# A change to a kernel

A Trainium2 kernel in raw Bass. Each change is traced through the code before it is run; then its result is given, and at the end why.

## The inputs

From the reference program:

~~~python
kernel_name = 'mk_perceiver_d1_seqx_r2_d1a2cd'
~~~

The reference program's inputs, by name, type and shape:

~~~text
x: float32 [8, 128, 512]
ctx_1024: float32 [8, 2048, 512]
L0_xattn_Wq: float32 [512, 512]
L0_xattn_Wk: float32 [512, 512]
L0_xattn_Wv: float32 [512, 512]
L0_xattn_Wo: float32 [512, 512]
L0_attn_key: float32 [1024, 2, 512]
L0_attn_value: float32 [1024, 2, 512]
L0_attn_in_w: float32 [1536, 512]
L0_attn_in_b: float32 [1536]
L0_attn_out_w: float32 [512, 512]
L0_attn_out_b: float32 [512]
L0_ffn_router_w: float32 [8, 512]
L0_ffn_w1: float32 [8, 512, 2048]
L0_ffn_w2: float32 [8, 2048, 512]
~~~

## The kernel

This version passes the check below. Parts that the changes do not touch are left out, as marked.

~~~python
import concourse.bass as bass
from concourse import mybir
from contextlib import ExitStack
from math import sqrt
f32 = mybir.dt.float32
f16 = mybir.dt.float16
bf16 = mybir.dt.bfloat16
i32 = mybir.dt.int32
u32 = mybir.dt.uint32
ALU = mybir.AluOpType
ACT = mybir.ActivationFunctionType
AX = mybir.AxisListType
P = 128
B, T, D = 8, 128, 512
S = 2048
H, HD = 16, 32
EC = D // P
# ... lines 18 to 22 left out
WSCALE = 1024.0
EPS = 1e-5
QMAX, QFLOOR = 127.0, 1e-8
ROUND = 1.5 * 2.0 ** 23
# ... lines 27 to 31 left out
class Steps:
    def __init__(self, eng, sem, base=0):
        self.eng, self.sem, self.base, self.n = eng, sem, base, 0
    def did(self, instruction):
        instruction.then_inc(self.sem, 1)
        self.n += 1
    def wait(self):
        self.eng.wait_ge(self.sem, self.base + self.n)
# ... lines 40 to 43 left out
    for sem, value in waits:
        eng.wait_ge(sem, value)
def cross_attention(nc, x, ctxT, wqT, wkT, wvT, woT, wiT, qoT, weights_q, wmax, wscale, x1, x1_stats, ident, ident16, ones, ones16):
    SLOTS = 4
    with ExitStack() as c:
        def sb(name, shape, dt):
            return c.enter_context(nc.sbuf_tensor(name, shape, dt))
        def sem(name):
            return c.enter_context(nc.semaphore(name))
        stage = sb("stage", [P, SLOTS, 2, 512], f32)
        ctx_hi = sb("ctx_hi", [P, KB, EC, 512], f16)
        ctx_lo = sb("ctx_lo", [P, KB, EC, 512], f16)
        w_hi = sb("w_hi", [P, 3, EC, D], f16)
        w_lo = sb("w_lo", [P, 3, EC, D], f16)
# ... lines 58 to 76 left out
        st = sb("st", [P, B, 6], f32)
        mv = sb("mv", [P, B, 2], f32)
# ... lines 79 to 89 left out
        po = c.enter_context(nc.psum_tensor("po", [P, 512], f32))
# ... lines 91 to 96 left out
        stage_in = [sem(f"stage_in{i}") for i in range(SLOTS)]
        stage_hi = sem("stage_hi")
        stage_lo = sem("stage_lo")
# ... lines 100 to 103 left out
        xt_ready = sem("xt_ready")
# ... lines 105 to 176 left out
        with nc.Block() as block:
# ... lines 178 to 301 left out
            def _(act):
# ... lines 303 to 321 left out
                def split_k(b, g, kb):
# ... lines 323 to 326 left out
                    act.activation(k_hi[:, 512 * kb:512 * kb + 512], proj[where % 2][:, :], ACT.Copy,
                                   scale=1.0 / WSCALE).then_inc(proj_act, 1)
# ... lines 329 to 356 left out
                def split_q(b):
# ... lines 358 to 362 left out
                    act.activation(q_hi[:, :, :], misc[:, :].rearrange("p (g t) -> p g t", g=G), ACT.Copy,
                                   scale=1.0 / WSCALE).then_inc(q_split_hi, 1)
# ... lines 365 to 431 left out
            def _(dve):
# ... lines 433 to 528 left out
                def body(b, last, steps):
                    first = first_batch(b)
# ... lines 531 to 614 left out
            def _(pe):
# ... lines 616 to 625 left out
                def project_v(b, half, piece, term):
# ... lines 627 to 637 left out
                    x_part, w_part = mm_terms(ctx_hi, ctx_lo, w_hi, w_lo)[term]
# ... lines 639 to 643 left out
                def project_k(b, g, kb, term):
# ... lines 645 to 649 left out
                    w_part, x_part = mm_terms(w_hi, w_lo, ctx_hi, ctx_lo)[term]
# ... lines 651 to 782 left out
                def body(b, last):
                    first = first_batch(b)
# ... lines 785 to 865 left out
E_, F = 8, 2048
TOPK = 2
CAP = int(1.25 * B * T * TOPK / E_) + 1
FQ = F // 512
CT = -(-CAP // P)
TB = -(-CAP // HD)
PAD = HD * TB - CAP
NST = 4
ORDER = [("a", 0), ("a", 1), ("b", 0), ("a", 2), ("b", 1), ("a", 3), ("b", 2), ("b", 3)]
SLOT = {item: s for s, item in enumerate(ORDER)}
ROWS = [min(P, CAP - P * i) for i in range(CT)]
EARLY = 4
# ... lines 878 to 885 left out
def split_high(act, stage, stage_in, w_hi, stage_hi, e, s):
    act.wait_ge(stage_in[s % NST], 16 * (2 * e + s // NST + 1))
    act.activation(w_hi[:, s], stage[:, s % NST], ACT.Copy, scale=WSCALE).then_inc(stage_hi, 1)
def split_low(dve, stage, w_hi, w_lo, stage_hi, stage_lo, e, s):
    dve.wait_ge(stage_hi, 8 * e + s + 1)
    dve.scalar_tensor_tensor(w_lo[:, s], stage[:, s % NST], WSCALE, w_hi[:, s],
                             ALU.mult, ALU.subtract).then_inc(stage_lo, 1)
def quantised_self_attention(nc, weights_q, wscale, in_b, out_b, w1, w2, stage, stage_in, x1, x1_stats, ident, ident16):
# ... lines 894 to 900 stand in the diff
        def sem(name):
            return c.enter_context(nc.semaphore(name))
        wi_q = sb("wi_q", [P, 3, EC, D], f16)
        qo_q = sb("qo_q", [P, EC, D], f16)
        bqk = sb("bqk", [P, 2 * EC], f32)
        bv = sb("bv", [P, D], f32)
        bo = sb("bo_sb", [P, D], f32)
# ... lines 908 to 918 left out
        pick = sb("pick", [P, 2, P], f16)
# ... lines 920 to 926 left out
        mv = sb("mv2", [P, B, 2], f32)
# ... lines 928 to 931 left out
        tile_max = sb("tile_max", [P, 3, B], f32)
        part = sb("part", [P, 4], f32)
        wide = sb("wide", [P, 3, P], f32)
        amount = sb("amount", [P, 1], f32)
        scale = {n: sb(f"scale_{n}", [P, 1], f32) for n in ("x", "q", "qx", "xq", "h", "how", "y")}
        inv = {n: sb(f"inv_{n}", [P, 1], f32) for n in ("x", "q", "h", "y")}
        heads = qk[:, 0:EC, :]
        y = qk[:, EC:2 * EC, :].rearrange("p c (a d) -> p (c a) d", d=D)
        h_int = q_int
        pa = c.enter_context(nc.psum_tensor("pa", [P, 4, 512], f32))
# ... lines 942 to 948 left out
        xt_ready, xt_hi_ready, xt_lo_ready = sem("xt_ready2"), sem("xt_hi_ready2"), sem("xt_lo_ready2")
# ... lines 950 to 962 left out
        head_copied, head_ready = sem("head_copied"), sem("head_ready")
# ... lines 964 to 969 stand in the diff
            return a[:, :, T * t:T * t + T]
        def in_groups(a, s):
            half = a.rearrange("p (n g) -> p g n", g=B)
            return half[:, 4 * (s % 2):4 * (s % 2) + 4, :]
# ... lines 974 to 978 left out
        def of_tile(a, t):
            return a[:, :, T * t:T * t + T]
        with nc.Block() as block:
            @block.sync
            def _(sp):
                sp.dma_start(wi_q[:, :, :, :], weights_q[:, 0:3, :, :]).then_inc(wi_in, 16)
                sp.dma_start(bqk[:, :], in_b[0:2 * D].rearrange("(c p) -> p c", p=P), allow_slow_non_contiguous=True).then_inc(bias_in, 16)
                sp.dma_start(bv[:, :], in_b[2 * D:3 * D].rearrange("(a d) -> a d", a=1).to_broadcast([P, D])).then_inc(bias_in, 16)
# ... lines 987 to 991 left out
            def _(gp):
# ... lines 993 to 1016 left out
                for t in range(B):
                    if t >= 2:
                        gp.wait_ge(xt_ready, t - 1)
                    gp.tensor_scalar(xn[:, t % 2, :], x1[:, t, :], rs[:, t:t + 1], shift[:, t:t + 1],
                                     ALU.mult, ALU.add).then_inc(xn_ready, 1)
                make_constants()
                gp.wait_ge(x_scaled, 1)
                for g in range(B):
# ... lines 1025 to 1030 stand in the diff
                act.activation(std[:, :], var[:, :], ACT.Sqrt).then_inc(std_ready, 1)
                for t in range(B):
                    act.wait_ge(xt_ready, t + 1)
# ... lines 1034 to 1037 left out
                for f in range(G):
                    q_f = qk[:, f, :]
                    act.activation(q_f, q_f, ACT.Identity, bias=up, scale=inv["x"][:, :]).then_inc(q_step, 1)
# ... lines 1041 to 1043 left out
                    act.activation(q_f, q_f, ACT.Identity, bias=up, scale=scale["xq"][:, :]).then_inc(q_step, 1)
# ... lines 1045 to 1047 left out
                def copy_heads(s):
                    act.wait_ge(pv_done, s + 1)
                    act.activation(in_groups(heads[:, s // 2, :], s), whole(pb[:, s % 2, :]), ACT.Copy, scale=scale["x"][:, :]).then_inc(head_copied, 1)
                for s in range(NS):
# ... lines 1052 to 1054 left out
                    act.activation(probs[:, s % 2], pa[:, :, :], ACT.Exp, scale=scale["qx"][:, :]).then_inc(e_ready, 1)
                    if s:
# ... lines 1057 to 1071 stand in the diff
                steps = Steps(dve, v_step)
                rounds = [0]
                def do(instruction):
                    steps.did(instruction)
                    steps.wait()
                def across_partitions(n):
                    dve.tensor_copy(wide[:, 0:n, :], part[:, 0:n].unsqueeze(2).to_broadcast([P, n, P])).then_inc(wide_ready, 1)
# ... lines 1079 to 1084 left out
                def absmax(out, in_, axes=AX.X):
                    steps.did(dve.tensor_reduce(out, in_, axes, ALU.max, apply_absolute_value=True))
# ... lines 1087 to 1170 left out
                steps.wait()
                do(dve.tensor_reduce(part[:, 0:1], tile_max[:, 0, :], AX.X, ALU.max))
                across_partitions(1)
# ... lines 1174 to 1198 stand in the diff
                def transpose_wide(n):
                    rounds[0] += 1
                    pe.wait_ge(wide_ready, rounds[0])
                    for i in range(n):
                        last = pe.transpose(pt[0][:, P * i:P * i + P], wide[:, i, :], ident[:, :])
                    last.then_inc(wide_t, 1)
                def transpose_xn(t):
# ... lines 1206 to 1210 left out
                    last.then_inc(xt_ready, 1)
# ... lines 1212 to 1314 left out
                pe.transpose(pt[0][:, 0:P], mx[:, :, :, :].rearrange("p j s i -> p (j s i)"), ident[:, :]).then_inc(m_turned, 1)
# ... lines 1316 to 1322 left out
                        widen(s - 1)
                widen(NS - 1)
# ... lines 1325 to 1339 stand in the diff
        def sb(name, shape, dt):
            return c.enter_context(nc.sbuf_tensor(name, shape, dt))
        def sem(name):
            return c.enter_context(nc.semaphore(name))
        rw = sb("rw", [P, EC, HD], f32)
        fold = sb("fold", [P, E_], f32)
# ... lines 1346 to 1352 stand in the diff
        rs = sb("rs3", [P, B], f32)
        upper = sb("upper", [P, P], f16)
        ones_sq = sb("ones_sq", [P, P], f16)
        expert_i = sb("expert_i", [P, E_], i32)
        expert_f = sb("expert_f", [P, E_], f32)
        logits = sb("logits", [P, B, E_], f32)
# ... lines 1359 to 1362 left out
        both = sb("both", [P, B, E_], f16)
        before = sb("before", [P, B, E_], f16)
        rank_e = sb("rank_e", [P, B, E_], f32)
# ... lines 1366 to 1386 left out
        whose = sb("whose", [P, CT, 2], f32)
        whose_i = sb("whose_i", [P, CT], i32)
        final = sb("final", [P, CT, D], f32)
        ph = [c.enter_context(nc.psum_tensor(f"ph{i}", [P, 512], f32)) for i in range(2)]
        po = [c.enter_context(nc.psum_tensor(f"po3_{i}", [P, 512], f32)) for i in range(EC)]
        pt = [c.enter_context(nc.psum_tensor(f"ptx{i}", [P, 512], f32)) for i in range(2)]
        turned = [pt[0], pt[1], ph[0]]
        pick = h_lo
        place_i = hf[:, 0, :].bitcast(i32)
        zeros = final[:, 0, :]
        xt = xg[:, 0:2 * EC, :].rearrange("p (a c) t -> p a c t", c=EC)
        shares = o_sb[:, 0:B, :]
# ... lines 1399 to 1405 stand in the diff
        a_ready = sem("a_ready")
        a_done = sem("a_done")
        h_step, h_ready = sem("h_step"), sem("h_ready")
# ... lines 1409 to 1411 left out
        o_stored = sem("o_stored")
        whose_in, whose_ready = sem("whose_in"), sem("whose_ready")
# ... lines 1414 to 1420 stand in the diff
        share_read = sem("share_read")
        rw_in, zeroed, filled = sem("rw_in"), sem("zeroed3"), sem("filled")
        made = sem("made3")
        v_step = sem("v_step3")
        var_ready, std_ready = sem("var_ready3"), sem("std_ready3")
        xn_ready, turned_ready, xt_read, logit_ready = (sem(n) for n in ("xn_ready3", "xt_ready3", "xt_read3", "logit_ready"))
        xn_hi_ready, picked = sem("xn_hi_ready"), sem("picked")
# ... lines 1428 to 1436 left out
        with nc.Block() as block:
# ... lines 1438 to 1462 left out
            def _(gp):
# ... lines 1464 to 1503 left out
                gp.memset(final[:, :, :], 0.0).then_inc(whose_set, 1)
                gp.memset(whose[:, :, :], DROPPED).then_inc(whose_set, 1)
                for t in range(B):
                    gp.indirect_dma_start(last_rows, bass.IndirectOffsetOnAxis(ap=last_i[:, t:t + 1], axis=0),
                                          last_row[:, t, :], None, bounds_check=CAP - 1, oob_is_err=False).then_inc(sent, 16)
                gp.wait_ge(sent, 16 * B * (TOPK + 1))
                gp.wait_ge(whose_set, 2)
                for i in range(CT):
                    gp.dma_start(whose[0:ROWS[i], i, :], last_rows[P * i:P * i + ROWS[i], :]).then_inc(whose_in, 16)
                with nc.Fori(1, E_ - 1, engines=(mybir.EngineType.Pool,), hint_back_edge=True) as e:
                    body(e)
                gp.wait_ge(o_stored, 16 * EC * (E_ - 1))
                for t in range(B):
                    for k in range(TOPK):
                        gp.indirect_dma_start(pair[:, t, k, :], None, obuf,
                                              bass.IndirectOffsetOnAxis(ap=slot_i[:, k, t:t + 1], axis=0)).then_inc(got[t // 4], 16)
# ... lines 1520 to 1532 stand in the diff
                def split(e, s):
                    if not (isinstance(e, int) and e == 0):
                        wait_used(act, e, s)
                    split_high(act, stage, stage_in, w_hi, stage_hi, e, s)
                def silu(e, q, chunks=range(4)):
                    for f in chunks:
                        n = 16 * e + 4 * q + f
                        act.wait_ge(a_ready, n + 1)
                        if not (isinstance(e, int) and e == 0 and q == 0 and f < 2):
                            act.wait_ge(h_ready, n - 1)
                        act.activation(hf[:, f % 2, :], ph[f % 2][:, 0:CAP], ACT.Silu, scale=1.0 / WSCALE).then_inc(a_done, 1)
                def split_x(e, chunks):
                    for i in chunks:
                        act.wait_ge(xt_ready, EC * e + i + 1)
                        rows = po[i] if isinstance(e, int) and e == 0 else turned_x[:, i, :]
# ... lines 1548 to 1553 stand in the diff
                        split(e + 1, 0)
                        split(e + 1, 1)
                    silu(e, 2)
                    if not last:
                        split(e + 1, 2)
                    silu(e, 3)
                    if not last:
# ... lines 1561 to 1573 stand in the diff
                    act.wait_ge(turned_ready, t + 1)
                    if t >= 2:
                        act.wait_ge(share_ready, t - 1)
                    act.activation(xt[:, t % 2], pt[t % 2][:, :].rearrange("p (c t) -> p c t", c=EC), ACT.Copy).then_inc(xt_read, 1)
# ... lines 1578 to 1587 stand in the diff
                silu(0, 1)
                split(0, 5)
                split(0, 6)
                silu(0, 2)
                split(0, 7)
# ... lines 1593 to 1601 stand in the diff
            @block.vector
            def _(dve):
                def split(e, s):
                    split_low(dve, stage, w_hi, w_lo, stage_hi, stage_lo, e, s)
                def split_h(e, q, chunks=range(4)):
                    if 0 in chunks and not (isinstance(e, int) and e == 0 and q < 2):
                        dve.wait_ge(b_done, 4 * e + q - 1)
                    for f in chunks:
                        n = 16 * e + 4 * q + f
                        at = 4 * (q % 2) + f
                        dve.wait_ge(a_done, n + 1)
                        dve.tensor_copy(h_hi[:, at, :], hf[:, f % 2, :]).then_inc(h_step, 1)
                        dve.wait_ge(h_step, n + 1)
                        dve.tensor_tensor(h_lo[:, at, :], hf[:, f % 2, :], h_hi[:, at, :], ALU.subtract).then_inc(h_ready, 1)
                def split_x(e, chunks):
                    for i in chunks:
                        if isinstance(e, int) and e == 0:
                            dve.wait_ge(xt_ready, i + 1)
                            dve.tensor_copy(xt_lo[:, i, :], low[i][:, 0:CAP]).then_inc(xt_lo_ready, 1)
                            continue
                        dve.wait_ge(xt_hi_ready, EC * e + i + 1)
                        dve.tensor_tensor(xt_lo[:, i, :], turned_x[:, i, 0:CAP], xt_hi[:, i, :], ALU.subtract).then_inc(xt_lo_ready, 1)
# ... lines 1624 to 1628 left out
                def turn_out(e):
# ... lines 1630 to 1632 left out
                    for i in range(EC):
                        dve.transpose(o_sb[:, :, HD * i:HD * i + HD],
                                      po[i][:, 0:HD * TB].rearrange("p (b t) -> p b t", t=HD)).then_inc(ot_ready, 1)
                def read_columns(e):
                    for i in range(EC):
                        dve.wait_ge(b_done, 4 * e + 4 + i)
                        dve.tensor_scalar(ot_sb[:, i, :], po[i][:, 0:CAP], 1.0 / WSCALE, None, ALU.mult).then_inc(ot_ready, 1)
                def add_pairs(t):
                    dve.wait_ge(got[t // 4], 64 * TOPK)
                    dve.scalar_tensor_tensor(x1[:, t, :], pair[:, t, 0, :], gates[:, 0, t:t + 1], x1[:, t, :],
                                             ALU.mult, ALU.add).then_inc(step, 1)
                    dve.wait_ge(step, t + 2)
                    dve.scalar_tensor_tensor(x1[:, t, :], pair[:, t, 1, :], gates[:, 1, t:t + 1], x1[:, t, :],
# ... lines 1646 to 1653 stand in the diff
                        dve.tensor_tensor(x1[:, :, :], x1[:, :, :], xn3[:, :, :], ALU.add).then_inc(step, 1)
                        dve.wait_ge(step, 1)
                    if not last:
                        split(e + 1, 0)
# ... lines 1658 to 1669 stand in the diff
                        split_h(e, 3)
# ... lines 1671 to 1677 stand in the diff
                        turn_out(e)
                steps = Steps(dve, v_step)
                def do(instruction):
                    steps.did(instruction)
                    steps.wait()
                def send_rows(half):
                    ts = slice(TH * half, TH * half + TH)
                    for k in range(TOPK):
                        steps.did(dve.tensor_tensor(masked[:, k, ts, :], hot[:, k, ts, :], rank_e[:, ts, :], ALU.mult))
                    steps.wait()
                    do(dve.tensor_reduce(rank[:, :, ts], masked[:, :, ts, :], AX.X, ALU.add))
                    do(dve.tensor_scalar(keep[:, :, ts], rank[:, :, ts], float(CAP), None, ALU.is_lt))
                    do(dve.tensor_scalar(slot[:, :, ts], rank[:, :, ts], float(CAP - 1), None, ALU.min))
                    do(dve.scalar_tensor_tensor(slot[:, :, ts], chosen[:, :, ts], float(CAP), slot[:, :, ts], ALU.mult, ALU.add))
                    do(dve.tensor_scalar(send[:, :, ts], keep[:, :, ts], -DROPPED, DROPPED, ALU.mult, ALU.add))
                    do(dve.tensor_tensor(send[:, :, ts], send[:, :, ts], slot[:, :, ts], ALU.add))
                    dve.tensor_copy(send_i[:, :, ts], send[:, :, ts]).then_inc(send_ready, 1)
                def weigh_rows():
                    dve.wait_ge(exp_ready, 1)
                    do(dve.tensor_scalar(gates[:, 0, :], e2[:, :], 1.0, None, ALU.add))
                    do(dve.reciprocal(gates[:, 0, :], gates[:, 0, :]))
                    do(dve.tensor_tensor(gates[:, 1, :], gates[:, 0, :], e2[:, :], ALU.mult))
                    do(dve.tensor_tensor(gates[:, :, :], gates[:, :, :], keep[:, :, :], ALU.mult))
                    in_last = hot[:, :, :, E_ - 1]
                    do(dve.tensor_scalar(other[:, :, :], in_last, -1.0, 1.0, ALU.mult, ALU.add))
                    do(dve.tensor_tensor(late[:, :, :], gates[:, :, :], in_last, ALU.mult))
                    do(dve.tensor_tensor(last_row[:, :, 1], late[:, 0, :], late[:, 1, :], ALU.add))
                    dve.tensor_copy(last_row[:, :, 0], token_i[:, :])
                    do(dve.tensor_tensor(late[:, 0, :], in_last[:, 0, :], in_last[:, 1, :], ALU.add))
                    do(dve.tensor_scalar(late[:, 0, :], late[:, 0, :], -DROPPED, DROPPED, ALU.mult, ALU.add))
                    do(dve.tensor_tensor(late[:, 0, :], late[:, 0, :], rank_e[:, :, E_ - 1], ALU.add))
                    dve.tensor_copy(last_i[:, :], late[:, 0, :])
                    do(dve.tensor_tensor(slot[:, :, :], slot[:, :, :], other[:, :, :], ALU.mult))
                    dve.tensor_copy(slot_i[:, :, :], slot[:, :, :])
                    dve.scalar_tensor_tensor(gates[:, :, :], gates[:, :, :], 1.0 / WSCALE, other[:, :, :],
# ... lines 1713 to 1726 stand in the diff
                rsqrt_from_std(dve, steps, rs, std, var)
# ... lines 1728 to 1733 stand in the diff
                for t in range(B):
                    dve.wait_ge(xn_hi_ready, t + 1)
                    dve.tensor_tensor(xn_lo[:, t, :], xn3[:, t, :], xn_hi[:, t, :], ALU.subtract).then_inc(picked, 1)
                for half in range(2):
# ... lines 1738 to 1744 stand in the diff
                    for t in tiles:
                        steps.did(dve.max_index(top_i[:, t, :], top[:, t, :], logits[:, t, :]))
                    dve.tensor_tensor(gap[:, ts], top[:, ts, 1], top[:, ts, 0], ALU.subtract).then_inc(gap_ready, 1)
                    steps.wait()
                    do(dve.tensor_copy(chosen[:, :, ts].rearrange("p k t -> p t k"), top_i[:, ts, 0:TOPK]))
# ... lines 1750 to 1752 left out
                    steps.wait()
                    dve.tensor_tensor(both[:, ts, :], hot[:, 0, ts, :], hot[:, 1, ts, :], ALU.add).then_inc(both_ready, 1)
                    dve.wait_ge(both_ready, half + 1)
                    for t in tiles:
                        if t:
                            dve.tensor_tensor(before[:, t, :], before[:, t - 1, :], both[:, t - 1, :], ALU.add).then_inc(before_ready, 1)
# ... lines 1759 to 1772 stand in the diff
                split_h(0, 1)
                split(0, 3)
                split(0, 4)
                split_h(0, 2)
                split(0, 5)
# ... lines 1778 to 1800 stand in the diff
                    wait_each(pe, (stage_hi, 8 * e + s + 1), (stage_lo, 8 * e + s + 1))
                def hidden(e, q, chunks=range(4)):
                    s = SLOT["a", q]
                    if 0 in chunks:
# ... lines 1805 to 1834 left out
                def last_output(e):
                    s = SLOT["b", FQ - 1]
                    wait_split(e, s)
                    pe.wait_ge(h_ready, 16 * e + 16)
# ... lines 1839 to 1848 left out
                def turn_column(e, j):
                    if j == 0:
                        pe.wait_ge(a_done, 16 * e + 16)
                    pe.wait_ge(ot_ready, EC * e + j + 1)
                    for i in range(CT):
# ... lines 1854 to 1869 stand in the diff
                    if t >= 2:
                        pe.wait_ge(xt_read, t - 1)
                    for e in range(EC):
                        last = pe.transpose(pt[t % 2][:, P * e:P * e + P], xn3[:, t, P * e:P * e + P], ident[:, :])
                    last.then_inc(turned_ready, 1)
# ... lines 1875 to 1881 stand in the diff
                    out = pr[:, TH * E_ * half:TH * E_ * half + TH * E_]
                    pe.wait_ge(both_ready, half + 1)
                    pe.wait_ge(made, 4)
                    pe.matmul(out, upper[:, :], both[:, tiles, :].rearrange("p t e -> p (t e)"), start=True, stop=False)
                    pe.wait_ge(before_ready, TH * half + TH - 1)
# ... lines 1887 to 1889 left out
                for t in range(B):
# ... lines 1891 to 1893 left out
                    for e in range(EC):
                        last = pe.matmul(ps[t // TH][HD * e:HD * e + HD, T * (t % TH):T * (t % TH) + T], rw[:, e, :], xt[:, t % 2, e, :],
                                         start=True, stop=True, tile_position=(0, HD * e))
                    last.then_inc(share_ready, 1)
# ... lines 1898 to 1907 stand in the diff
                    output(e, 0, range(4))
                    hidden(e, 2)
# ... lines 1910 to 1920 left out
def build_block(nc, x, ctxT, wqT, wkT, wvT, woT, wiT, in_b, qoT, out_b, rwT, w1, w2, out):
    xbuf = nc.dram_tensor("xbuf", [E_ * CAP + PAD, D], f32).ap()
    obuf = nc.dram_tensor("obuf", [(E_ - 1) * CAP + PAD, D], f32).ap()
    weights_q = nc.dram_tensor("weights_q", [P, 4, EC, 512], f16).ap()
    wmax = nc.dram_tensor("wmax", [P, 2], f32).ap()
    last_rows = nc.dram_tensor("last_rows", [CAP, 2], f32).ap()
    with ExitStack() as c:
        def sb(name, shape, dt):
            return c.enter_context(nc.sbuf_tensor(name, shape, dt))
        x1 = sb("x1", [P, B, D], f32)
        ident = sb("ident", [P, P], f32)
# ... lines 1932 to 1934 left out
        slot_i = sb("slot_i", [P, TOPK, B], i32)
        gates = sb("gates", [P, TOPK, B], f32)
        last_i = sb("last_i", [P, B], i32)
        last_row = sb("last_row", [P, B, 2], f32)
        constants(nc, ident, ident16, ones, ones16)
        x1_stats = sb("x1_stats", [P, B, 6], f32)
        wscale = sb("wscale", [P, 2], f32)
        cross_attention(nc, x, ctxT, wqT, wkT, wvT, woT, wiT, qoT, weights_q, wmax, wscale, x1, x1_stats,
                        ident, ident16, ones, ones16)
        stage_in = [c.enter_context(nc.semaphore(f"w_in{i}")) for i in range(NST)]
        stage_hi, stage_lo = (c.enter_context(nc.semaphore(n)) for n in ("w_hi_ready", "w_lo_ready"))
        with nc.sbuf_tensor("stage_w", [P, NST, EC, 512], f32) as stage:
            quantised_self_attention(nc, weights_q, wscale, in_b, out_b, w1, w2, stage, stage_in, x1, x1_stats,
# ... lines 1948 to 1954 stand in the diff
    import concourse.bacc as bacc
# ... lines 1956 to 1958 left out
    w1_rows, w2 = np.asarray(L0_ffn_w1).swapaxes(1, 2), np.asarray(L0_ffn_w2)
    w1_rows = np.concatenate([w1_rows[:1], in_blocks(w1_rows[1:])])
    w2 = np.concatenate([in_blocks(w2[:-1]), w2[-1:]])
# ... lines 1962 to 1973 left out
~~~

## The check

Each version is built for the chip and then run in the instruction-level simulator with its race detector on. The run must end, and the outputs must be finite and agree with the reference within bounds. A version can fail by a data race, a semaphore race, a deadlock, NaN or inf, wrong values, a read of memory that it has not written, or a refusal by the build. The simulator fills memory that was never written with NaN and refuses most reads of bytes that still belong to an earlier tile.

## Change 1, to the kernel above

~~~diff
--- before.py
+++ after.py
@@ -894,7 +894,10 @@
     NS = 2 * G
     GT = P // B
     MASK_ROWS = GT + 1
-    Y_DVE = 3
+    H_DVE = (1, 3, 5)
+    Y_DVE, Y_GP = (0,), (1, 2)
+    Y_ACT = (3, 4, 5, 6, 7)
+    Y_ORDER = (0, 3, 1, 4, 5, 2, 6, 7)
     with ExitStack() as c:
         def sb(name, shape, dt):
             return c.enter_context(nc.sbuf_tensor(name, shape, dt))
@@ -964,6 +967,7 @@
         h_scaled, h_round, h_ready = sem("h_scaled"), sem("h_round"), sem("h_ready2")
         y_ready, y_read = sem("y_ready"), sem("y_read")
         y_scaled, y_step, y_int = sem("y_scaled"), sem("y_step"), sem("y_int")
+        h_dve, y_gp = sem("h_dve"), sem("y_gp")
         def tokens(s):
             return slice(512 * (s % 2), 512 * (s % 2) + 512)
         def of_tile(a, t):
@@ -1025,6 +1029,11 @@
                     gp.tensor_scalar(v_val[:, g, :], v_val[:, g, :], inv["x"][:, :], ROUND, ALU.mult, ALU.add).then_inc(v_int_step, 1)
                     gp.wait_ge(v_int_step, g + 1)
                     gp.tensor_scalar(v_val[:, g, :], v_val[:, g, :], -ROUND, 1.0, ALU.add, ALU.mult).then_inc(v_ready, 1)
+                gp.wait_ge(y_scaled, 1)
+                for n, t in enumerate(Y_GP):
+                    gp.tensor_scalar(y[:, t, :], y[:, t, :], inv["y"][:, :], ROUND, ALU.mult, ALU.add).then_inc(y_gp, 1)
+                    gp.wait_ge(y_gp, 2 * n + 1)
+                    gp.tensor_scalar(y[:, t, :], y[:, t, :], -ROUND, 1.0, ALU.add, ALU.mult).then_inc(y_gp, 1)
             @block.scalar
             def _(act):
                 act.wait_ge(var_ready, 1)
@@ -1057,15 +1066,15 @@
                         copy_heads(s - 1)
                 copy_heads(NS - 1)
                 act.wait_ge(h_scaled, 1)
-                for t in range(B):
+                for n, t in enumerate(t for t in range(B) if t not in H_DVE):
                     h_t = of_tile(heads, t)
                     act.activation(h_t, h_t, ACT.Identity, bias=up, scale=inv["h"][:, :]).then_inc(h_round, 1)
-                    act.wait_ge(h_round, t + 1)
+                    act.wait_ge(h_round, n + 1)
                     act.activation(of_tile(h_int, t), h_t, ACT.Identity, bias=down).then_inc(h_ready, 1)
                 act.wait_ge(y_scaled, 1)
-                for t in range(Y_DVE, B):
+                for n, t in enumerate(Y_ACT):
                     act.activation(y[:, t, :], y[:, t, :], ACT.Identity, bias=up, scale=inv["y"][:, :]).then_inc(y_step, 1)
-                    act.wait_ge(y_step, t - Y_DVE + 1)
+                    act.wait_ge(y_step, n + 1)
                     act.activation(y[:, t, :], y[:, t, :], ACT.Identity, bias=down).then_inc(y_int, 1)
             @block.vector
             def _(dve):
@@ -1174,25 +1183,34 @@
                 do(dve.tensor_scalar(scale["h"][:, :], part[:, 0:1], 1.0 / QMAX, QFLOOR, ALU.mult, ALU.max))
                 dve.reciprocal(inv["h"][:, :], scale["h"][:, :]).then_inc(h_scaled, 1)
                 do(dve.tensor_tensor(scale["how"][:, :], scale["h"][:, :], wscale[:, 1:2], ALU.mult))
-                for t in range(B):
-                    dve.wait_ge(y_ready, t + 1)
-                    dve.scalar_tensor_tensor(y[:, t, :], pa[:, t % 2, :], scale["how"][:, :], bo[:, :],
-                                             ALU.mult, ALU.add).then_inc(y_read, 1)
-                    dve.wait_ge(y_read, t + 1)
-                    absmax(tile_max[:, 0, t:t + 1], y[:, t, :])
+                for n, t in enumerate(H_DVE):
+                    h_t = of_tile(heads, t)
+                    dve.tensor_scalar(h_t, h_t, inv["h"][:, :], ROUND, ALU.mult, ALU.add).then_inc(h_dve, 1)
+                    dve.wait_ge(h_dve, 2 * n + 1)
+                    dve.tensor_scalar(of_tile(h_int, t), h_t, -ROUND, QMAX, ALU.add, ALU.min).then_inc(h_dve, 1)
+                for n in range(B // 2):
+                    tiles = y[:, 2 * n:2 * n + 2, :]
+                    dve.wait_ge(y_ready, n + 1)
+                    dve.scalar_tensor_tensor(tiles, pa[:, 2 * (n % 2):2 * (n % 2) + 2, :], scale["how"][:, :],
+                                             bo[:, :].unsqueeze(1).to_broadcast([P, 2, D]), ALU.mult, ALU.add).then_inc(y_read, 1)
+                    dve.wait_ge(y_read, n + 1)
+                    absmax(tile_max[:, 0, n:n + 1], tiles, AX.XY)
                 steps.wait()
-                do(dve.tensor_reduce(part[:, 0:1], tile_max[:, 0, :], AX.X, ALU.max))
+                do(dve.tensor_reduce(part[:, 0:1], tile_max[:, 0, 0:B // 2], AX.X, ALU.max))
                 across_partitions(1)
                 do(dve.tensor_scalar(scale["y"][:, :], part[:, 0:1], 1.0 / QMAX, QFLOOR, ALU.mult, ALU.max))
                 dve.reciprocal(inv["y"][:, :], scale["y"][:, :]).then_inc(y_scaled, 1)
                 dve.wait_ge(y_scaled, 1)
-                first = y[:, 0:Y_DVE, :]
-                do(dve.tensor_scalar(first, first, inv["y"][:, :], ROUND, ALU.mult, ALU.add))
-                do(dve.tensor_scalar(first, first, -ROUND, QMAX, ALU.add, ALU.min))
-                dve.scalar_tensor_tensor(x1[:, 0:Y_DVE, :], first, scale["y"][:, :], x1[:, 0:Y_DVE, :], ALU.mult, ALU.add)
-                for t in range(Y_DVE, B):
-                    dve.wait_ge(y_int, t - Y_DVE + 1)
-                    dve.scalar_tensor_tensor(x1[:, t, :], y[:, t, :], scale["y"][:, :], x1[:, t, :], ALU.mult, ALU.add)
+                for t in Y_DVE:
+                    do(dve.tensor_scalar(y[:, t, :], y[:, t, :], inv["y"][:, :], ROUND, ALU.mult, ALU.add))
+                    do(dve.tensor_scalar(y[:, t, :], y[:, t, :], -ROUND, QMAX, ALU.add, ALU.min))
+                for t in Y_ORDER:
+                    if t in Y_ACT:
+                        dve.wait_ge(y_int, Y_ACT.index(t) + 1)
+                    if t in Y_GP:
+                        dve.wait_ge(y_gp, 2 * Y_GP.index(t) + 2)
+                    do(dve.scalar_tensor_tensor(x1[:, t, :], y[:, t, :], scale["y"][:, :], x1[:, t, :], ALU.mult, ALU.add))
+                    dve.bn_stats(x1_stats[:, t, :], x1[:, t, :])
             @block.tensor
             def _(pe):
                 rounds = [0]
@@ -1325,15 +1343,19 @@
                 transpose_wide(1)
                 pe.wait_ge(wo_in, 16)
                 for t in range(B):
-                    pe.wait_ge(h_ready, t + 1)
-                    if t >= 2:
-                        pe.wait_ge(y_read, t - 1)
+                    if t in H_DVE:
+                        pe.wait_ge(h_dve, 2 * H_DVE.index(t) + 2)
+                    else:
+                        pe.wait_ge(h_ready, t + 1 - sum(d < t for d in H_DVE))
+                    if t >= 4 and t % 2 == 0:
+                        pe.wait_ge(y_read, t // 2 - 1)
                     for e in range(EC):
-                        last = pe.matmul(pa[:, t % 2, :], h_int[:, e, T * t:T * t + T],
+                        last = pe.matmul(pa[:, t % 4, :], h_int[:, e, T * t:T * t + T],
                                          qo_q[:, e, :], start=e == 0, stop=e == EC - 1)
-                    last.then_inc(y_ready, 1)
+                    if t % 2:
+                        last.then_inc(y_ready, 1)
                 transpose_wide(1)
-def route_and_experts(nc, rwT, w1, w2, stage, w_hi, w_lo, stage_in, stage_hi, stage_lo, x1, slot_i, gates, last_i, last_row, last_rows, xbuf,
+def route_and_experts(nc, rwT, w1, w2, stage, w_hi, w_lo, stage_in, stage_hi, stage_lo, x1, x1_stats, slot_i, gates, last_i, last_row, last_rows, xbuf,
                       obuf, out, ident):
     TH = B // 2
     with ExitStack() as c:
@@ -1346,7 +1368,6 @@
         xn3 = sb("xn3", [P, B, D], f32)
         place = sb("place", [P, CAP], f16)
         first_rank = sb("first_rank", [P, B], f32)
-        st = sb("st3", [P, B, 6], f32)
         mv = sb("mv3", [P, B, 2], f32)
         var = sb("var3", [P, B], f32)
         std = sb("std3", [P, B], f32)
@@ -1399,7 +1420,7 @@
         ot_sb = turned_x[:, :, 0:CAP]
         halves = pair[:, :, 1, :].bitcast(f16)
         xn_hi, xn_lo = halves[:, :, 0:D], halves[:, :, D:2 * D]
-        ps, pl, pr = po[2:4], ph[0], ph[1]
+        ps, pl, pr = po[2:4], (ph[0], po[2]), ph[1]
         low = [pt[0], pt[1], ph[0], ph[1]]
         xg_in = sem("xg_in")
         xt_ready, xt_hi_ready, xt_lo_ready = sem("xg_t_ready"), sem("xg_hi_ready"), sem("xg_lo_ready")
@@ -1414,7 +1435,7 @@
         whose_set = whose_ready
         got = [sem(f"got{t}") for t in range(2)]
         step, summed, stored = sem("step5"), sem("summed"), sem("stored")
-        final_in, final_ready, final_out = sem("final_in"), sem("final_ready"), sem("final_out")
+        final_ready, final_out = sem("final_ready"), sem("final_out")
         rows_out = out.rearrange("b t d -> (b t) d")
         fold_ready = sem("fold_ready")
         share_ready = sem("share_ready")
@@ -1520,13 +1541,10 @@
                 gp.wait_ge(whose_ready, 3)
                 gp.wait_ge(stored, 16 * B)
                 for i in range(CT):
-                    gp.indirect_dma_start(final[:, i, :], None, rows_out,
-                                          bass.IndirectOffsetOnAxis(ap=whose_i[:, i:i + 1], axis=0),
-                                          bounds_check=B * T - 1, oob_is_err=False).then_inc(final_in, 16)
-                for i in range(CT):
                     gp.wait_ge(final_ready, i + 1)
                     gp.indirect_dma_start(rows_out, bass.IndirectOffsetOnAxis(ap=whose_i[:, i:i + 1], axis=0),
-                                          final[:, i, :], None, bounds_check=B * T - 1, oob_is_err=False).then_inc(final_out, 16)
+                                          final[:, i, :], None, bounds_check=B * T - 1, oob_is_err=False,
+                                          compute_op=ALU.add).then_inc(final_out, 16)
                 gp.wait_ge(final_out, 16 * CT)
             @block.scalar
             def _(act):
@@ -1548,6 +1566,7 @@
                         act.activation(xt_hi[:, i, :], rows[:, 0:CAP], ACT.Copy).then_inc(xt_hi_ready, 1)
                 def body(e, last):
                     silu(e, 0)
+                    split(e, 6)
                     split(e, 7)
                     silu(e, 1)
                     if not last:
@@ -1561,13 +1580,10 @@
                         for s in (3, 4, 5):
                             split(e + 1, s)
                         split_x(e + 1, range(EC))
-                        split(e + 1, 6)
                 def read_shares(half):
                     act.wait_ge(share_ready, TH * half + TH)
                     act.activation(shares[:, TH * half:TH * half + TH, :], ps[half][:, :].rearrange("p (t n) -> p t n", t=TH),
                                    ACT.Copy).then_inc(share_read, 1)
-                for s in range(2):
-                    split_high(act, stage, stage_in, w_hi, stage_hi, 0, s)
                 act.wait_ge(var_ready, 1)
                 act.activation(std[:, :], var[:, :], ACT.Sqrt).then_inc(std_ready, 1)
                 for t in range(B):
@@ -1578,10 +1594,10 @@
                     if t == TH:
                         read_shares(0)
                 read_shares(1)
+                for s in range(EARLY):
+                    split_high(act, stage, stage_in, w_hi, stage_hi, 0, s)
                 act.wait_ge(gap_ready, 2)
                 act.activation(e2[:, :], gap[:, :], ACT.Exp).then_inc(exp_ready, 1)
-                for s in range(2, EARLY):
-                    split_high(act, stage, stage_in, w_hi, stage_hi, 0, s)
                 split_x(0, range(EC))
                 silu(0, 0)
                 split(0, 4)
@@ -1593,9 +1609,11 @@
                 split(1, 0)
                 split(1, 1)
                 silu(0, 3)
+                split(1, 2)
+                split(1, 3)
                 split_x(1, range(EC))
-                for s in range(2, 7):
-                    split(1, s)
+                split(1, 4)
+                split(1, 5)
                 with nc.Fori(1, E_ - 1, engines=(mybir.EngineType.Activation,), hint_back_edge=True) as e:
                     body(e, False)
                 body(E_ - 1, True)
@@ -1646,8 +1664,10 @@
                                              ALU.mult, ALU.add).then_inc(summed, 1)
                 def body(e, last):
                     split_h(e, 0)
+                    split(e, 6)
+                    split_h(e, 1, range(2))
                     split(e, 7)
-                    split_h(e, 1)
+                    split_h(e, 1, range(2, 4))
                     if last:
                         dve.wait_ge(whose_in, 16 * CT)
                         dve.tensor_copy(whose_i[:, :], whose[:, :, 0]).then_inc(whose_ready, 1)
@@ -1658,12 +1678,11 @@
                         split(e + 1, 1)
                     split_h(e, 2)
                     if last:
-                        for t in range(5):
+                        for t in range(4):
                             add_pairs(t)
-                        for f in range(4):
-                            split_h(e, 3, range(f, f + 1))
-                            if f < 3:
-                                add_pairs(5 + f)
+                        split_h(e, 3)
+                        for t in range(4, B):
+                            add_pairs(t)
                     else:
                         split(e + 1, 2)
                         turn_x(e + 1)
@@ -1671,7 +1690,6 @@
                         for s in (3, 4, 5):
                             split(e + 1, s)
                         split_x(e + 1, range(EC))
-                        split(e + 1, 6)
                     if last:
                         read_columns(e)
                     else:
@@ -1713,14 +1731,8 @@
                                              ALU.mult, ALU.mult).then_inc(send_ready, 1)
                 for i in range(2):
                     steps.did(dve.memset(po[i][:, CAP:HD * TB], 0.0))
-                do(dve.tensor_tensor(fold[:, :], ident[:, 0:E_], ident[:, HD:HD + E_], ALU.add))
-                do(dve.tensor_tensor(fold[:, :], fold[:, :], ident[:, 2 * HD:2 * HD + E_], ALU.add))
-                dve.tensor_tensor(fold[:, :], fold[:, :], ident[:, 3 * HD:3 * HD + E_], ALU.add).then_inc(fold_ready, 1)
                 for t in range(B):
-                    steps.did(dve.bn_stats(st[:, t, :], x1[:, t, :]))
-                steps.wait()
-                for t in range(B):
-                    steps.did(dve.bn_aggr(mv[:, t, :], st[:, t, :]))
+                    steps.did(dve.bn_aggr(mv[:, t, :], x1_stats[:, t, :]))
                 steps.wait()
                 dve.tensor_scalar(var[:, :], mv[:, :, 1], EPS, None, ALU.add).then_inc(var_ready, 1)
                 dve.wait_ge(std_ready, 1)
@@ -1728,6 +1740,9 @@
                 for t in range(B):
                     dve.tensor_scalar(xn3[:, t, :], x1[:, t, :], mv[:, t, 0:1], rs[:, t:t + 1],
                                       ALU.subtract, ALU.mult).then_inc(xn_ready, 1)
+                do(dve.tensor_tensor(fold[:, :], ident[:, 0:E_], ident[:, HD:HD + E_], ALU.add))
+                do(dve.tensor_tensor(fold[:, :], fold[:, :], ident[:, 2 * HD:2 * HD + E_], ALU.add))
+                dve.tensor_tensor(fold[:, :], fold[:, :], ident[:, 3 * HD:3 * HD + E_], ALU.add).then_inc(fold_ready, 1)
                 dve.wait_ge(made, 6)
                 do(dve.tensor_copy(expert_f[:, :], expert_i[:, :]))
                 do(dve.memset(before[:, 0, :], 0.0))
@@ -1738,7 +1753,7 @@
                     tiles = range(TH * half, TH * half + TH)
                     ts = slice(TH * half, TH * half + TH)
                     dve.wait_ge(logit_ready, half + 1)
-                    do(dve.tensor_copy(logits[:, ts, :], pl[:, TH * E_ * half:TH * E_ * half + TH * E_].rearrange("p (t e) -> p t e", t=TH)))
+                    do(dve.tensor_copy(logits[:, ts, :], pl[half][:, TH * E_ * half:TH * E_ * half + TH * E_].rearrange("p (t e) -> p t e", t=TH)))
                     for t in tiles:
                         steps.did(dve.max(top[:, t, :], logits[:, t, :]))
                     steps.wait()
@@ -1759,14 +1774,13 @@
                             dve.wait_ge(before_ready, t)
                     dve.wait_ge(rank_ready, half + 1)
                     do(dve.tensor_copy(rank_e[:, ts, :], pr[:, TH * E_ * half:TH * E_ * half + TH * E_].rearrange("p (t e) -> p t e", t=TH)))
-                do(dve.scalar_tensor_tensor(first_rank[:, :], rank_e[:, :, 0], 1.0, both[:, :, 0], ALU.add, ALU.mult))
-                for t in range(B):
-                    dve.tensor_scalar(pick[:, t, :], place[:, :], first_rank[:, t:t + 1], None, ALU.is_equal).then_inc(picked, 1)
+                    do(dve.scalar_tensor_tensor(first_rank[:, ts], rank_e[:, ts, 0], 1.0, both[:, ts, 0], ALU.add, ALU.mult))
+                    for t in tiles:
+                        dve.tensor_scalar(pick[:, t, :], place[:, :], first_rank[:, t:t + 1], None, ALU.is_equal).then_inc(picked, 1)
+                send_rows(0)
                 split(0, 0)
-                send_rows(0)
-                split_x(0, range(2))
                 send_rows(1)
-                split_x(0, range(2, EC))
+                split_x(0, range(EC))
                 split(0, 1)
                 split_h(0, 0)
                 split(0, 2)
@@ -1778,23 +1792,21 @@
                 split(0, 6)
                 split_h(0, 3)
                 split(0, 7)
-                split(1, 0)
-                split(1, 1)
+                weigh_rows()
+                for s in range(4):
+                    split(1, s)
                 turn_x(1)
                 split_x(1, range(EC))
-                weigh_rows()
-                split(1, 2)
                 turn_out(0)
-                for s in range(3, 7):
-                    split(1, s)
+                split(1, 4)
+                split(1, 5)
                 with nc.Fori(1, E_ - 1, engines=(mybir.EngineType.DVE,), hint_back_edge=True) as e:
                     body(e, False)
                 body(E_ - 1, True)
                 for i in range(CT):
                     dve.wait_ge(o_turned, i + 1)
-                    dve.wait_ge(final_in, 16 * CT)
-                    dve.scalar_tensor_tensor(final[0:ROWS[i], i, :], turned[i][0:ROWS[i], :], whose[0:ROWS[i], i, 1:2],
-                                             final[0:ROWS[i], i, :], ALU.mult, ALU.add).then_inc(final_ready, 1)
+                    dve.tensor_scalar(final[0:ROWS[i], i, :], turned[i][0:ROWS[i], :], whose[0:ROWS[i], i, 1:2],
+                                      None, ALU.mult).then_inc(final_ready, 1)
             @block.tensor
             def _(pe):
                 def wait_split(e, s):
@@ -1854,16 +1866,17 @@
                         last = pe.transpose(turned[i][0:ROWS[i], P * j:P * j + P], ot_sb[:, j, P * i:P * i + ROWS[i]], ident[:, :])
                         if j == EC - 1:
                             last.then_inc(o_turned, 1)
-                def pick_rows():
-                    for i in range(EC):
+                def pick_rows(chunks, tiles):
+                    for i in chunks:
                         for x_part, bank in ((xn_hi, po[i]), (xn_lo, low[i])):
-                            for t in range(B):
-                                if i == 0 and x_part is xn_hi:
+                            for t in tiles:
+                                if i == chunks[0] and x_part is xn_hi:
                                     pe.wait_ge(xn_hi_ready, t + 1)
                                     pe.wait_ge(picked, B + t + 1)
                                 last = pe.matmul(bank[:, 0:CAP], x_part[:, t, P * i:P * i + P], pick[:, t, :],
                                                  start=t == 0, stop=t == B - 1)
-                        last.then_inc(xt_ready, 1)
+                        if tiles[-1] == B - 1:
+                            last.then_inc(xt_ready, 1)
                 pe.wait_ge(rw_in, 16)
                 def transpose_xn(t):
                     pe.wait_ge(xn_ready, t + 1)
@@ -1875,7 +1888,7 @@
                 def add_shares(half):
                     pe.wait_ge(share_read, half + 1)
                     for t in range(TH * half, TH * half + TH):
-                        last = pe.matmul(pl[:, E_ * t:E_ * t + E_], shares[:, t, :], fold[:, :], start=True, stop=True)
+                        last = pe.matmul(pl[half][:, E_ * t:E_ * t + E_], shares[:, t, :], fold[:, :], start=True, stop=True)
                     last.then_inc(logit_ready, 1)
                 def rank_tokens(half):
                     tiles = slice(TH * half, TH * half + TH)
@@ -1898,10 +1911,12 @@
                     if t == TH + 1:
                         pe.wait_ge(fold_ready, 1)
                         add_shares(0)
+                add_shares(1)
                 rank_tokens(0)
-                add_shares(1)
+                pick_rows((0, 1), range(TH))
                 rank_tokens(1)
-                pick_rows()
+                pick_rows((0, 1), range(TH, B))
+                pick_rows((2, 3), range(B))
                 def body(e, last):
                     hidden(e, 0)
                     hidden(e, 1)
@@ -1948,7 +1963,7 @@
                                      ident, ident16)
             with nc.sbuf_tensor("w_hi3", [P, 8, EC, 512], f16) as w_hi, nc.sbuf_tensor("w_lo3", [P, 8, EC, 512], f16) as w_lo:
                 split = (stage, w_hi, w_lo, stage_in, stage_hi, stage_lo)
-                route_and_experts(nc, rwT, w1, w2, *split, x1, slot_i, gates, last_i, last_row, last_rows, xbuf, obuf, out, ident)
+                route_and_experts(nc, rwT, w1, w2, *split, x1, x1_stats, slot_i, gates, last_i, last_row, last_rows, xbuf, obuf, out, ident)
 def kernel(x, ctx_1024, L0_xattn_Wq, L0_xattn_Wk, L0_xattn_Wv, L0_xattn_Wo, L0_attn_key, L0_attn_value,
            L0_attn_in_w, L0_attn_in_b, L0_attn_out_w, L0_attn_out_b, L0_ffn_router_w, L0_ffn_w1, L0_ffn_w2):
     import numpy as np
~~~

### Trace

1. Hunks in order.
- Constants `H_DVE`, `Y_DVE`, `Y_GP`, `Y_ACT` and `Y_ORDER` appear; semaphores `h_dve` and `y_gp` are added.
- GpSimd rounds y tiles 1 and 2. ScalarE rounds head tiles 0, 2, 4, 6, 7 and y tiles 3 to 7.
- VectorE rounds head tiles 1, 3, 5, drains `pa` in bank pairs, and writes `x1_stats`.
- TensorE writes `pa[:, t % 4]`, and `y_ready` counts pairs.
- `st3` goes; `x1_stats` is passed in. `pl` becomes `(ph[0], po[2])`. `final_in` and its gather go; the last scatter adds.
- Splits (e,6), (0,0..3) and (1,2..5) move. `add_pairs`, `fold`, `weigh_rows` and `send_rows(0)` move. `pick`/`first_rank` go by half.
- VectorE's last step becomes a product. `pick_rows` takes chunks and tiles; `add_shares(1)` precedes `rank_tokens(0)`.

2. Head rounding. Does VectorE read `inv["h"]` too early? `dve.reciprocal(inv["h"]...)` increments `h_scaled`, on which VectorE never waits. Next is `do(... scale["how"] ...)`, which completes and is waited for. The Trainium skill gives VectorE a strict FIFO queue and says one intervening op removes the stale read. The old `weigh_rows` also publishes uncounted `last_i` through a later `send_ready`, so a later increment covers earlier ops. The full `v_step` wait therefore covers the reciprocal.

3. Head counts. VectorE, n=0: increments reach 1, wait 1, then 2; n=1: wait 3, then 4; n=2: wait 5, then 6. TensorE waits 2, 4, 6 for t=1, 3, 5. ScalarE gives `h_ready` 1..5 for tiles 0, 2, 4, 6, 7; `t + 1 - sum(d < t)` gives 1, 2, 3, 4, 5. Its own `h_round` wait is n+1. The engines write disjoint 128-column tiles. `h_int` is `q_int`; its old reader is the score matmul, ahead of the PV results whose maximum feeds `inv["h"]`. Each count names one completed tile.

4. `pa` banks. t=0,1 fill banks 0,1 and t=3 completes banks 2,3. VectorE n=0 waits `y_ready` 1 and reads 0:2; n=1 waits 2 and reads 2:4. At t=4 TensorE waits `y_read` 1, which frees 0,1; at t=6 it waits 2, which frees 2,3. Do banks 2,3 at t=2 still have an Exp reader? Exp reads all four banks of `pa` to produce `probs`, and the head maximum depends on all the PV products. That closes it. The last pair is n=3, `y_ready` 4, increment on t=7. The operands are [P,2,512], with one PSUM input and `bo` broadcast from SBUF, which is legal. A VectorE read across several banks matches the skill's note.

5. Maximum of y. `tile_max[:, 0, n:n+1]` is written for n=0..3 and `0:B // 2` is reduced, so no stale column enters. `steps.wait()` follows the four reductions. The XY axes cover the two free dimensions of the tile pair.

6. Rounding y. GpSimd waits `y_scaled` 1, published after all y reads and the reciprocal. For n=0 it waits `y_gp` 1 and ends at 2; for n=1 it waits 3 and ends at 4. VectorE waits 2 for tile 1 and 4 for tile 2. ScalarE ends at `y_int` 5 for tiles 3..7, matching `Y_ACT.index(t) + 1`. Tile 0 is VectorE's own. All operands are SBUF. Without `QMAX` the quotient is at most about 127 and rounds to 127. All eight tiles occur once in `Y_ORDER`.

7. `x1_stats`. Each x1 tile is updated under `do`, then `bn_stats` writes six values. Its last write has no increment; the route block's `bn_aggr` reads it. Can it read stale data? The old code likewise ended with an uncounted x1 write that the next block read, in `nc.Block()` sequence on the same engine. Every tile's statistics are refreshed, and `st3` is replaced exactly.

8. Router banks. `ps[0]` is `po[2]` and `pl[1]` is now also `po[2]`. Does `add_shares(1)` overwrite shares still being read? It waits `share_read` 2, and ScalarE's first increment came after reading `po[2]`. `pl[0]` is `ph[0]`, so VectorE reading half 0 does not meet the half 1 writes. `fold` now follows `xn_ready`; TensorE waits `fold_ready` before share 0, and VectorE needs nothing from the shares to reach it.

9. Rank and pick order. `logit_ready` reaches 2 before rank 0. VectorE half 0 issues `both_ready` 1 and `before_ready` 3, waits `rank_ready` 1, copies, then raises `picked` from 8 to 12. TensorE's first picks wait 9..12. VectorE half 1 needs only `logit_ready` 2 before `both_ready` 2 and `before_ready` 7; TensorE then runs rank 1 and VectorE raises `picked` to 16. No cycle appears.

10. Open groups. First picks open groups in `po[0]`, `pt[0]`, `po[1]`, `pt[1]`. Rank 1 uses `ph[1]` in between, so its start cannot clear their bits. Tiles 4..7 continue with start false, stop at t=7. Chunks 2,3 then write `po[2]`, `ph[0]`, `po[3]`, `ph[1]`: `picked` 16 follows the VectorE copies of half 1 logits and ranks, and `share_read` 2 covers `po[3]`. `pt` was read by ScalarE before share products; that reading precedes `share_read` 2. `xt_ready` increments come only with tile 7, giving 1, 2, 3, 4. The pads 321:352 lie outside `0:CAP`.

11. Expert 0. ScalarE issues highs 0..3 before waiting `gap_ready`; they need loads only. VectorE's `split(0, 0)` waits `stage_hi` 1 after `send_rows(0)`. `exp_ready` comes before ScalarE's `split_x(0)`, so the earlier `weigh_rows()` cannot wait on work behind it. VectorE's splits 1,0..3 have matching highs ahead of ScalarE's `split_x(1)`. Slot order stays increasing on both engines.

12. Loop. Split (1,5) precedes body 1, which adds (1,6), (1,7), then (2,0..5). A middle trip, e=4, does 4,6, 4,7, 5,0..5; the last does only 7,6 and 7,7. ScalarE silu 0 needs VectorE `split_h(e, 0)`, which precedes VectorE split 6. ScalarE split 7 needs only a load whose stage slot was freed by (e,3), and the release of the slot by expert e-1. The lines of `wait_used` and of the loads are left out; no cycle follows from printed ones. TensorE first needs slot 6 at `output(e, 2)`.

13. Last trip. `add_pairs` runs t=0..7 in order, so `step` waits 2..9 hold. Gathers depend on stores of experts 0 to 6 only, so delaying `split_h(e, 3)` closes no loop.

14. Final add. Stored rows hold x1; the old code gathered them, added the product and overwrote. Now the scatter adds the product. Can an add precede a store? GpSimd waits `stored` 16*8, as before. Can rows repeat? Each token has at most one slot in the last expert, so valid indices are unique across the three DMAs; unused ones are out of bounds and skipped. The skill's warnings on repeated indices and overlapping accumulates are met. It allows accumulation through GpSimd's software DMA. `final` is float32; its memset precedes `whose_in`, on which VectorE waits, and that wait also covers `whose`. Rows past `ROWS` stay zero and dropped. The accepted spelling of `compute_op` is not printed elsewhere.

15. Weighing. No certain or possible fault is established. The riskiest new access is the accumulating scatter to `rows_out`, closed by `gp.wait_ge(stored, 16 * B)` and unique rows; next is `po[2]` as `pl[1]`, closed by `pe.wait_ge(share_read, half + 1)`. Residual risk lies in left-out load order and builder acceptance. The forecast is a pass.

Verdict before the run: it passes the check (chance of passing: 82 in 100).

### Result

The version passed the check. It also gave the right result on a Trainium2 chip.

## Why change 1 passed

A near version failed with a data race:

~~~text
PsumBankConflict: PSUM bank conflict (core 0): PE WRITE(ph0) and the earlier DVE READ(ph0) both use PSUM bank 0, partitions 0-31, and nothing orders them: the earlier instruction is DVE instruction #871 and engine PE is only synchronized with DVE instructions through #860.
Prior Instruction I-10139 : DVE TensorCopy wait:S[logit_ready]>=1 out=[dt.float32@logits_set:[[64, 128], [1, 32]]] in=[dt.float32@ph0_set:[[512, 128], [1, 32]]]  update:S[v_step3]++1
[cut]
~~~

From that version to this one:

~~~diff
--- before.py
+++ after.py
@@ -1421,5 +1421,5 @@
         halves = pair[:, :, 1, :].bitcast(f16)
         xn_hi, xn_lo = halves[:, :, 0:D], halves[:, :, D:2 * D]
-        ps, pl, pr = po[2:4], ph[0], ph[1]
+        ps, pl, pr = po[2:4], (ph[0], po[2]), ph[1]
         low = [pt[0], pt[1], ph[0], ph[1]]
         xg_in = sem("xg_in")
@@ -1754,5 +1754,5 @@
                     ts = slice(TH * half, TH * half + TH)
                     dve.wait_ge(logit_ready, half + 1)
-                    do(dve.tensor_copy(logits[:, ts, :], pl[:, TH * E_ * half:TH * E_ * half + TH * E_].rearrange("p (t e) -> p t e", t=TH)))
+                    do(dve.tensor_copy(logits[:, ts, :], pl[half][:, TH * E_ * half:TH * E_ * half + TH * E_].rearrange("p (t e) -> p t e", t=TH)))
                     for t in tiles:
                         steps.did(dve.max(top[:, t, :], logits[:, t, :]))
@@ -1889,5 +1889,5 @@
                     pe.wait_ge(share_read, half + 1)
                     for t in range(TH * half, TH * half + TH):
-                        last = pe.matmul(pl[:, E_ * t:E_ * t + E_], shares[:, t, :], fold[:, :], start=True, stop=True)
+                        last = pe.matmul(pl[half][:, E_ * t:E_ * t + E_], shares[:, t, :], fold[:, :], start=True, stop=True)
                     last.then_inc(logit_ready, 1)
                 def rank_tokens(half):
~~~

The easiest place to break is the router's second half. `add_shares(1)` now runs before `rank_tokens(0)`. Earlier, `rank_tokens(0)` stood in front of it. Its `pe.wait_ge(both_ready, half + 1)` could pass only after VectorE had copied the half 0 logits, and that protected the single bank `pl = ph[0]`.

After the reordering, TensorE waits only for `share_read`, which ScalarE raises. Nothing there orders TensorE after VectorE's copy. The near version kept `pl = ph[0]`, and the message names this pair: PE WRITE(ph0) against a DVE TensorCopy that waits `S[logit_ready]>=1` and reads 32 columns. Disjoint columns do not help, because the Trainium skill's PSUM page makes bank and quadrant the unit of collision; the message applies it to bank 0, partitions 0-31.

`(ph[0], po[2])` sends half 1 elsewhere. `po[2]` is also `ps[0]`; its ScalarE read is covered by `pe.wait_ge(share_read, half + 1)`, value 2. Later picks into `po[2]` and `ph[0]` follow the chunk (0, 1) picks, which waited for `picked` 16, after both logits copies.

The trace in hindsight. The forecast was right. Step 8 decided it: half 1 products go to `po[2]`, away from VectorE's read of `ph[0]`, after `share_read` 2; step 10 closed the later reuse through `picked` 16. Steps 3 and 4 lean on score and PV lines that are left out. Step 12 left `wait_used` and the loads open, and step 14 left `compute_op` open; the pass settles that the build accepts the accumulating scatter and that no deadlock arose in the simulated run. The correct result on the chip is reported separately.

To carry over. When TensorE work is moved ahead of a block that waits on VectorE, check whether that wait also protected a PSUM bank VectorE still reads; disjoint columns of one bank on the same partitions do not separate the engines.
